# A change to a kernel

A Trainium2 kernel in Tile for eight cores. Each change is traced through the code before it is run; then its result is given, and at the end why.

## The inputs

From the reference program:

~~~python
kernel_name = 'mk_decoder_preln_d1_seqx_r4_b41b0b'
~~~

The reference program's inputs, by name, type and shape, before any split over the cores:

~~~text
x: bfloat16 [2, 512, 512]
ctx_2048: bfloat16 [2, 1024, 512]
L0_attn_Wq: bfloat16 [512, 512]
L0_attn_Wk: bfloat16 [512, 512]
L0_attn_Wv: bfloat16 [512, 512]
L0_attn_Wo: bfloat16 [512, 512]
L0_attn_gamma: bfloat16 [32]
L0_attn_beta: bfloat16 [32]
L0_xattn_Wq: bfloat16 [512, 512]
L0_xattn_bq: bfloat16 [512]
L0_xattn_Wkv: bfloat16 [512, 1024]
L0_xattn_bkv: bfloat16 [1024]
L0_xattn_Wp: bfloat16 [512, 512]
L0_xattn_bp: bfloat16 [512]
L0_ffn_gate_w: bfloat16 [8, 512]
L0_ffn_w1: bfloat16 [8, 352, 512]
L0_ffn_w2: bfloat16 [8, 352, 512]
L0_ffn_w3: bfloat16 [8, 512, 352]
L0_ffn_sw1: bfloat16 [704, 512]
L0_ffn_sw2: bfloat16 [704, 512]
L0_ffn_sw3: bfloat16 [512, 704]
~~~

## The kernel

This version passes the check below. Parts that the changes do not touch are left out, as marked.

~~~python
import math
import numpy as np
import ml_dtypes
import concourse.bass as bass
from concourse import mybir
F32 = mybir.dt.float32
BF = mybir.dt.bfloat16
U16 = mybir.dt.uint16
U8 = mybir.dt.uint8
I16 = mybir.dt.int16
AF = mybir.ActivationFunctionType
ALU = mybir.AluOpType
AX = mybir.AxisListType
ET = mybir.EngineType
GROUPS = [list(range(8))]
CORES = ("core_a", "core_b", "hbm")
LN255 = math.log(255.0)
QS = 1.0 / math.sqrt(32.0)
def input_shard_spec():
    return {
        "x": ("core_a", ("core_b", "hbm"), None),
        "ctx_2048": ("core_a", ("core_b", "hbm"), None),
        "L0_attn_Wq": (CORES, None),
        "L0_attn_Wk": (CORES, None),
        "L0_attn_Wv": (CORES, None),
        "L0_ffn_w1": (CORES, None, None),
        "L0_ffn_w2": (CORES, None, None),
        "L0_ffn_w3": (CORES, None, None),
    }
def _const_tables():
    p = np.arange(128)
    ident = np.eye(128)
    same = (p[:, None] // 32) == (p[None, :] // 32)
    cent = np.eye(128) - same / 32.0
    tri = (p[:, None] <= p[None, :]).astype(np.float64)
    bo = ((p[:, None] // 32) == np.arange(4)[None, :]) / 32.0
    rep = np.zeros((128, 128))
    rep[:32] = np.arange(32)[:, None] == (p[None, :] % 32)
    sel = np.zeros((8, 8, 128))
    for e in range(8):
        sel[e, e, :] = 1.0
    c = np.concatenate([ident, cent, rep, bo, tri], axis=1)
    return c.astype(ml_dtypes.bfloat16), sel.reshape(8, 1024).astype(ml_dtypes.bfloat16)
def kernel(tc, ins, outs):
    nc = tc.nc
    V, S, P, G, D = nc.vector, nc.scalar, nc.tensor, nc.gpsimd, nc.sync
    ctab, stab = _const_tables()
    cdram = nc.inline_tensor(ctab, name="ctab")
    sdram = nc.inline_tensor(stab, name="stab")
    def vcopy(out, in_):
        V.tensor_copy(out, in_)
    def scopy(out, in_):
        S.copy(out, in_)
    def exchange(cc, sem, out, in_, **pattern):
        inc = cc.remote_dma_broadcast_einops(out, in_, remote_sem=cc.sems[sem], **pattern)
        cc.wait_inc(cc.sems[sem], inc, acquire=[out])
    GATHER = dict(repeat="R p f -> S p R f")
    SWAP = dict(rearrange="R P S F -> S P R F")
    with (
        tc.sbuf_pool(name="w", bufs=1) as W,
        tc.sbuf_pool(name="wk", bufs=2) as K,
# ... lines 62 to 73 stand in the diff
            G.tensor_tensor(rs[:], rs[:], mhalf[:, 0:n], ALU.pow)
            return rs
        def ln_row(src, name):
            st = K.tile([128, 6], F32, name=name + "st", bufs=1)
            mv = K.tile([128, 2], F32, name=name + "mv", bufs=1)
# ... lines 79 to 84 stand in the diff
        VA = W.tile([128, 8, 2, 512], BF, name="VA", tag="VA")
        oA = W.tile([128, 8, 64], BF, name="oA")
        man = tc.manual_schedule(engines={ET.PE, ET.DVE, ET.Activation, ET.Pool, ET.SP})
        man.__enter__()
        col = tc.collective(
            replica_groups=GROUPS,
            shared_outs=[xnA[:], vamall[:], KT[:], VA[:], oA[:]],
# ... lines 92 to 110 stand in the diff
        brow = W.tile([1, 2048], BF, name="brow")
        cx = L.tile([128, 2, 512], BF, name="cx")
# ... lines 113 to 120 stand in the diff
        ch = (pid % 2) * 256
        mhalf = W.tile([128, 8], F32, name="mhalf")
        G.memset(mhalf[:], -0.5)
        warm = W.tile([128, 1], F32, name="warm")
        G.tensor_tensor(warm[:], mhalf[:, 0:1], mhalf[:, 0:1], ALU.mult)
        G.tensor_tensor(warm[:], warm[:], mhalf[:, 0:1], ALU.pow)
        ones = W.tile([1, 256], BF, name="ones")
        G.memset(ones[:], 1.0)
        wact = K.tile([1, 1], F32, name="wact", bufs=1)
        S.activation(wact[:], mhalf[0:1, 0:1], AF.Exp)
        mv, rs = ln_row(xown[:], "l1")
# ... lines 132 to 140 stand in the diff
        for i in range(4):
            P.transpose(ps[:, i, :], xn[:, i * 128 : (i + 1) * 128], ident)
        xnS = L.tile([128, 512], BF, name="xnS")
        vcopy(xnS[:], ps[:].rearrange("p a b -> p (a b)"))
        exchange(cc, 0, xnA[:], xnS[:], **GATHER)
        qz = W.tile([128, 16, 128], BF, name="qz")
# ... lines 147 to 159 stand in the diff
        wT = L.tile([128, 3, 4, 64], BF, name="wT")
        ps = pss()
        psv = ps[:].rearrange("p a (m c o) -> p (a m) c o", m=2, c=4)
        for m in range(3):
# ... lines 164 to 179 stand in the diff
        iv = K.tile([128, 2, 16], F32, name="iv", bufs=1)
        pks = []
        for c in range(2):
            pk = psb()
            pks.append(pk[:].rearrange("p (h d) -> p h d", d=32))
            P.matmul(pk[:], ones[:, 0:128], brow[:, 0:512], start=True, stop=False)
            for a in range(4):
                P.matmul(pk[:], cxT[:, a, c * 128 : (c + 1) * 128], wkv[:, a, 0:512], start=False, stop=a == 3)
            V.tensor_reduce(am[:, c, :], pks[c], AX.X, ALU.max, apply_absolute_value=True)
        V.tensor_scalar(am[:], am[:], 1.0 / 127.0, 1e-8, ALU.mult, ALU.max)
        V.reciprocal(iv[:], am[:])
        for c in range(2):
            V.tensor_tensor(kqi[:, c, :].rearrange("p (h d) -> p h d", d=32), pks[c], iv[:, c, :].unsqueeze(2).to_broadcast([128, 16, 32]), ALU.mult)
        ps = pss()
        for m in range(2):
            for c in range(4):
                for b in range(2):
# ... lines 197 to 235 stand in the diff
                P.matmul(pv[:, 16 * m + 4 * t : 16 * m + 4 * t + 4], sq[:, m, t * 128 : (t + 1) * 128], bo, start=True, stop=True)
        ve = L.tile([128, 2, 4, 4], F32, name="ve")
# ... lines 238 to 262 stand in the diff
            pvT = psb((128, 2, 256))
            for a in range(2):
                j = 2 * half + a
                P.matmul(pvT[:, a, :], brow[:, 512 + j * 128 : 640 + j * 128], ones[:], start=True, stop=False)
                for c in range(4):
# ... lines 268 to 302 stand in the diff
        V.tensor_scalar(vs[:], vs[:], 1.0 / 127.0, 1e-8, ALU.mult, ALU.max)
        V.reciprocal(vi[:], vs[:])
        vqi = L.tile([128, 4, 256], I16, name="vqi")
# ... lines 306 to 349 stand in the diff
            P.matmul(py[:], o1T[:, j, :], woT[:, j, :], start=False, stop=j == 3)
# ... lines 351 to 391 stand in the diff
        F = fpool.__enter__()
        FA = F.tile([128, 8, 5312], BF, name="FA")
        with tc.collective(replica_groups=GROUPS, shared_outs=[FA[:]], sems=1) as cc:
            exchange(cc, 0, FA[:], fsl[:], **GATHER)
        w12 = FA[:, :, 0:3520].rearrange("p r (m x) -> p r m x", m=2)
        w12m = w12[:, :, :, 0:1536].rearrange("p r m (c i) -> p r m c i", c=4)
        w12x = w12[:, :, :, 1536:1760].rearrange("p r m (c i) -> p r m c i", c=2)
        w3m = FA[:, :, 3520:5056].rearrange("p r (i c) -> p r i c", i=3)
        w3x = FA[0:112, :, 5056:5312]
# ... lines 401 to 407 stand in the diff
        def st_S(h, x):
            if h > 15:
                return
            r0, n = PIECES[x]
            ps = PS.tile([128, n, 256], F32, name=f"S{n}", tag=f"S{n}", bufs=SLOTS[n])
            for u in range(n // 2):
                P.matmul(ps[:, 2 * u : 2 * u + 2, :], qz[:, h, :], KT[:, r0 + 2 * u : r0 + 2 * u + 2, h // 4, :], start=True, stop=True)
            sp[h, x] = ps
        def st_red(h, x):
            if h > 15:
                return
            prev = mn.get(h)
            mn[h] = K.tile([128, 1], F32, name="mn", bufs=8)
            junk = K.tile([128, PIECES[x][1] * 256], BF, name="junk", bufs=1)
            V.tensor_scalar(
                junk[:], sp[h, x][:].rearrange("p a b -> p (a b)"), LN255, 3.0e38 if prev is None else prev[:], ALU.add, ALU.min, accum_out=mn[h][:]
            )
        def st_exp(h, x):
            if h not in es:
                es[h] = K.tile([128, 8, 256], U8, name="e", bufs=3)
            r0, n = PIECES[x]
            S.activation(es[h][:, r0 : r0 + n, :].rearrange("p a b -> p (a b)"), sp[h, x][:].rearrange("p a b -> p (a b)"), AF.Exp, bias=mn[h][:], scale=-1.0, accum_out=acc[:, h, x : x + 1])
        def st_T(h, half):
            if h < 0:
                return
            pt = PS.tile([128, 4, 128], BF, name="t", tag="t", bufs=1)
            for i in range(4):
                P.transpose(pt[:, i, :], es[h][:, 4 * half + i, :].bitcast(BF), ident)
            pts[h, half] = pt
        def st_ev(h, half, copy):
            if h < 0:
                return
            raw = K.tile([128, 4, 128], U16, name="raw", bufs=3)
            copy(raw[:], pts[h, half][:].bitcast(U16))
            raws[h, half] = raw
        def st_un(h, half):
            if h < 0:
                return
            rT = K.tile([128, 4, 2, 128], BF, name="rT", bufs=3)
            G.tensor_copy(rT[:], raws[h, half][:].bitcast(U8).rearrange("p r (q b) -> p r b q", b=2))
            rTs[h, half] = rT
        def st_PV(h, half):
            if h < 0:
                return
            for i in range(8):
                P.matmul(po[:, h * 32 : h * 32 + 32], rTs[h, half][:, i // 2, i % 2, :], VA[:, 4 * half + i // 2, i % 2, h * 32 : h * 32 + 32], start=half == FIRST and i == 0, stop=half != FIRST and i == 7)
        for x in (2, 0, 1):
# ... lines 455 to 460 stand in the diff
            st_red(h + 1, 2)
            st_S(h + 1, 0)
            st_ev(h - 1, 0, vcopy)
            st_un(h - 1, 0)
            st_exp(h, 1)
            st_red(h + 1, 0)
            st_PV(h - 1, 1)
            st_S(h + 1, 1)
            st_T(h, 1)
            st_exp(h, 2)
# ... lines 471 to 478 stand in the diff
        st_PV(15, 1)
        st_PV(15, 0)
        rsum = K.tile([128, 16], F32, name="rsum", bufs=1)
        V.tensor_reduce(rsum[:], acc[:], AX.X, ALU.add)
        V.reciprocal(rsum[:], rsum[:])
        o2 = W.tile([128, 512], BF, name="o2")
        V.tensor_tensor(
            o2[:].rearrange("p (h d) -> p h d", d=32),
            po[:].rearrange("p (h d) -> p h d", d=32),
            rsum[:].unsqueeze(2).to_broadcast([128, 16, 32]),
# ... lines 489 to 494 stand in the diff
        def pss(shape=(128, 2, 512), dt=F32):
            return PS.tile(list(shape), dt, name="s", tag="s", bufs=3)
        def pst(shape=(128, 8, 128), dt=BF):
            return PS.tile(list(shape), dt, name="t", tag="t", bufs=1)
        def pso(shape=(128, 512)):
            return PS.tile(list(shape), F32, name="o", tag="o", bufs=1)
        o2T = transpose4(o2[:], "o2T", vcopy, pst)
        py = pso()
        P.matmul(py[:], ones[:, 0:128], brow[:, 1536:2048], start=True, stop=False)
        for j in range(4):
            P.matmul(py[:], o2T[:, j, :], wp2[:, j, :], start=False, stop=j == 3)
        x2 = W.tile([128, 512], F32, name="x2")
        V.tensor_tensor(x2[:], py[:], x1[:], ALU.add)
        mv, rs = ln_row(x2[:], "l3")
        x3f = W.tile([128, 512], F32, name="x3f")
        xhl = W.tile([128, 2, 512], BF, name="xhl")
        V.tensor_scalar(xhl[:, 0, :], x2[:], mv[:, 0:1], rs[:], ALU.subtract, ALU.mult)
        V.tensor_scalar(x3f[:], x2[:], mv[:, 0:1], rs[:], ALU.subtract, ALU.mult)
        V.tensor_tensor(xhl[:, 1, :], x3f[:], xhl[:, 0, :], ALU.subtract)
        x3T = transpose4(xhl[:, 0, :], "x3T", vcopy, pst)
        x3L = transpose4(xhl[:, 1, :], "x3L", scopy, pst)
        pg = pso()
        for i in range(8):
            P.matmul(pg[:, 0:8], (x3T if i < 4 else x3L)[:, i % 4, :], gT[:, i % 4, :], start=i == 0, stop=i == 7)
        m8 = K.tile([128, 8], F32, name="m8", bufs=1)
        V.max(m8[:], pg[:, 0:8])
        nm = K.tile([128, 1], F32, name="nm", bufs=1)
        V.tensor_scalar(nm[:], m8[:, 0:1], -1.0, None, ALU.mult)
        pe = K.tile([128, 8], F32, name="pe", bufs=1)
        psm = K.tile([128, 1], F32, name="psm", bufs=1)
        S.activation(pe[:], pg[:, 0:8], AF.Exp, bias=nm[:], scale=1.0, accum_out=psm[:])
        V.reciprocal(psm[:], psm[:])
        comb = K.tile([128, 8], F32, name="comb", bufs=1)
        combh = K.tile([128, 8], BF, name="combh", bufs=1)
        V.tensor_scalar(comb[:], pg[:, 0:8], m8[:, 1:2], psm[:], ALU.is_ge, ALU.mult)
        V.tensor_tensor(combh[:], comb[:], pe[:], ALU.mult)
        ps = pst()
        P.transpose(ps[0:8, 0, :], combh[:], ident)
        combT = K.tile([8, 128], BF, name="combT", bufs=1)
        vcopy(combT[:], ps[0:8, 0, :])
        combB = K.tile([128, 8, 128], BF, name="combB", bufs=1)
        for half in range(2):
            pcb = PS.tile([128, 4, 128], F32, name="t", tag="t", bufs=1)
            for i in range(4):
                P.matmul(pcb[:, i, :], sel[:, 4 * half + i, :], combT[:], start=True, stop=True)
            scopy(combB[:, 4 * half : 4 * half + 4, :], pcb[:])
        hs = {}
        def ffn_h(e):
            ph = pss([128, 2, 512])
            for m in range(2):
                for ic in range(3):
                    for cc in range(4):
                        P.matmul(ph[:, m, ic * 128 : (ic + 1) * 128], w12m[:, e, m, cc, ic * 128 : (ic + 1) * 128], x3T[:, cc, :], start=cc == 0, stop=cc == 3)
            sl = K.tile([128, 384], BF, name="sl", bufs=2)
            S.activation(sl[:], ph[:, 0, 0:384], AF.Silu)
            hT = W.tile([128, 3, 128], BF, name=f"hT{e}")
            V.tensor_tensor(hT[:].rearrange("p a b -> p (a b)"), sl[:], ph[:, 1, 0:384], ALU.mult)
            V.tensor_tensor(hT[:, 0:2, :], hT[:, 0:2, :], combB[:, e, :].unsqueeze(1).to_broadcast([128, 2, 128]), ALU.mult)
            V.tensor_tensor(hT[0:96, 2, :], hT[0:96, 2, :], combB[0:96, e, :], ALU.mult)
            hs[e] = hT
        def ffn_hx():
            ph = pss([128, 2, 512])
            for m in range(2):
                for p in range(4):
                    for cc in range(4):
                        P.matmul(ph[0:112, m, p * 128 : (p + 1) * 128], w12x[:, 2 * p + cc // 2, m, cc % 2, :], x3T[:, cc, :], start=cc == 0, stop=cc == 3)
            sl = K.tile([112, 512], BF, name="slx", bufs=1)
            S.activation(sl[:], ph[0:112, 0, :], AF.Silu)
            hT = W.tile([112, 4, 128], BF, name="hTx")
            V.tensor_tensor(hT[:].rearrange("p a b -> p (a b)"), sl[:], ph[0:112, 1, :], ALU.mult)
            hs["x"] = hT
        oA2, oB2 = (W.tile([128, 8, 256], BF, name=f"oall{c}", tag=("KT", "VA")[c]) for c in range(2))
        x3 = W.tile([128, 2, 256], BF, name="x3")
        def ffn_y(c):
            py = pso((128, 256)) if c == 0 else PS.tile([128, 256], F32, name="t", tag="t", bufs=1)
            for p in range(4):
                P.matmul(py[:], hs["x"][:, p, :], w3x[:, 2 * p + c, :], start=p == 0, stop=False)
            for e in range(8):
                for ic in range(3):
                    P.matmul(py[:], hs[e][:, ic, :], w3m[:, e, ic, c * 256 : (c + 1) * 256], start=False, stop=e == 7 and ic == 2)
            V.tensor_tensor(x3[:, c, :], py[:], x2[:, c * 256 : (c + 1) * 256], ALU.add)
            o = (oA2, oB2)[c]
            exchange(cc, c, o[:], x3[:, c, :], **GATHER)
            D.dma_start(out=outs[0][:, :, c * 256 : (c + 1) * 256].rearrange("b (t p) c -> p (b t) c", p=128), in_=o[:])
        with tc.manual_schedule(engines={ET.PE}):
# ... lines 580 to 582 left out
            with tc.collective(replica_groups=GROUPS, shared_outs=[oA2[:], oB2[:]], sems=2) as cc:
                ffn_y(0)
                ffn_y(1)
        ppool.__exit__(None, None, None)
        fpool.__exit__(None, None, None)
~~~

## The check

Each version is built for the chip and then run in the instruction-level simulator with its race detector on. The run must end, and the outputs must be finite and agree with the reference within bounds. A version can fail by a data race, a semaphore race, a deadlock, NaN or inf, wrong values, a read of memory that it has not written, or a refusal by the build. The simulator fills memory that was never written with NaN and refuses most reads of bytes that still belong to an earlier tile. Tile gives a tile its slot at its first write; tiles of one tag take their slots in the order in which the code first writes them, while other ready work may be reordered; a deadlock over slots is found when the kernel is built.

## Change 1, to the kernel above

~~~diff
--- before.py
+++ after.py
@@ -62,12 +62,18 @@
     ):
         lpool = tc.sbuf_pool(name="L", bufs=1)
         L = lpool.__enter__()
+        xpool = tc.psum_pool(name="px", bufs=1)
+        PX = xpool.__enter__()
         ppool = tc.psum_pool(name="p1", bufs=1)
         PS = ppool.__enter__()
         def pss(shape=(128, 2, 512), dt=F32):
             return PS.tile(list(shape), dt, name="s", tag="s", bufs=2)
         def psb(shape=(128, 512), dt=F32):
-            return PS.tile(list(shape), dt, name="b", tag="b", bufs=4)
+            return PS.tile(list(shape), dt, name="b", tag="b", bufs=3)
+        def pst8():
+            return psb((128, 8, 128), BF)
+        def pso(shape=(128, 512)):
+            return PX.tile(list(shape), F32, name="o", tag="o", bufs=1)
         def rstd(mv, n, name):
             rs = K.tile([128, n], F32, name=name, bufs=1)
             V.tensor_scalar(rs[:], mv, 1e-5, None, ALU.add)
@@ -79,6 +85,13 @@
             V.bn_stats(st[:], src)
             V.bn_aggr(mv[:], st[:])
             return mv, rstd(mv[:, 1:2], 1, name + "rs")
+        def transpose4(src, name, copy, get):
+            ps = get()
+            for i in range(4):
+                P.transpose(ps[:, i, :], src[:, i * 128 : (i + 1) * 128], ident)
+            o = W.tile([128, 4, 128], BF, name=name)
+            copy(o[:], ps[:, 0:4, :])
+            return o
         xnA = L.tile([128, 8, 512], BF, name="xnA")
         vamall = W.tile([128, 8, 4], F32, name="vamall")
         KT = W.tile([128, 8, 4, 256], BF, name="KT", tag="KT")
@@ -92,19 +105,15 @@
             sems=5,
         )
         cc = col.__enter__()
-        def load_w(name, n, eng, pool):
-            t = pool.tile([128, 4, n], BF, name=name)
-            eng.dma_start(out=t[:], in_=ins[name][:, :].rearrange("(a p) c -> p a c", p=128))
-            return t
+        gb = W.tile([32, 2], BF, name="gb")
+        S.dma_start(out=gb[:, 0:1], in_=ins["L0_attn_gamma"][:].unsqueeze(1))
+        S.dma_start(out=gb[:, 1:2], in_=ins["L0_attn_beta"][:].unsqueeze(1))
         xown = W.tile([128, 512], BF, name="xown")
         D.dma_start(out=xown[:], in_=ins["x"][0])
         cons = W.tile([128, 516], BF, name="cons")
         S.dma_start(out=cons[:], in_=cdram[:, :])
         ident, cent, rep, bo = cons[:, 0:128], cons[:, 128:256], cons[:, 256:384], cons[:, 384:388]
         tri = cons[:, 388:516]
-        gb = W.tile([32, 2], BF, name="gb")
-        S.dma_start(out=gb[:, 0:1], in_=ins["L0_attn_gamma"][:].unsqueeze(1))
-        S.dma_start(out=gb[:, 1:2], in_=ins["L0_attn_beta"][:].unsqueeze(1))
         w64 = L.tile([64, 3, 512], BF, name="w64")
         for i, n in enumerate(("L0_attn_Wq", "L0_attn_Wk", "L0_attn_Wv")):
             S.dma_start(out=w64[:, i, :], in_=ins[n][:, :])
@@ -113,8 +122,8 @@
         D.dma_start(out=cx[:], in_=ins["ctx_2048"][0].rearrange("(a p) c -> p a c", p=128))
         wkv = L.tile([128, 4, 1024], BF, name="wkv")
         wkvd = ins["L0_xattn_Wkv"][:, :].rearrange("(a p) c -> p a c", p=128)
+        D.dma_start(out=brow[:, 0:1024], in_=ins["L0_xattn_bkv"][:].unsqueeze(0))
         D.dma_start(out=wkv[:, :, 0:512], in_=wkvd[:, :, 0:512])
-        D.dma_start(out=brow[:, 0:1024], in_=ins["L0_xattn_bkv"][:].unsqueeze(0))
         pid = D.partition_id()
         r32 = pid * 32
         rx = (pid // 2) * 112 + 256
@@ -132,9 +141,9 @@
         pb = psb()
         P.matmul(pb[:, 0:2], rep[0:32, :], gb[:], start=True, stop=True)
         gcol = W.tile([128, 2], F32, name="gcol")
-        vcopy(gcol[:], pb[:, 0:2])
         bcol = W.tile([128, 1], BF, name="bcol")
-        vcopy(bcol[:], pb[:, 1:2])
+        scopy(gcol[:], pb[:, 0:2])
+        scopy(bcol[:], pb[:, 1:2])
         xn = L.tile([128, 512], BF, name="xn")
         V.tensor_scalar(xn[:], xown[:], mv[:, 0:1], rs[:], ALU.subtract, ALU.mult)
         ps = psb((128, 4, 128), BF)
@@ -147,13 +156,39 @@
         G.memset(qz[:], 0.0)
         fsl = W.tile([128, 5312], BF, name="fsl")
         G.memset(fsl[96:128, 5056:5312], 0.0)
+        gate = K.tile([1, 8], BF, name="gate", bufs=1)
+        D.dma_start(out=gate[:], in_=xnS[0:1, 0:8])
+        def load_w(name, n, eng, pool):
+            t = pool.tile([128, 4, n], BF, name=name)
+            eng.dma_start(out=t[:], in_=ins[name][:, :].rearrange("(a p) c -> p a c", p=128))
+            return t
+        D.dma_start(out=wkv[:, :, 512:1024], in_=wkvd[:, :, 512:1024])
+        wo1n = load_w("L0_attn_Wo", 512, D, L)
+        wq2 = load_w("L0_xattn_Wq", 512, D, W)
+        D.dma_start(out=brow[:, 1024:1536], in_=ins["L0_xattn_bq"][:].unsqueeze(0))
+        f1n = L.tile([128, 3, 512], BF, name="f1n")
+        f2n = L.tile([128, 3, 512], BF, name="f2n")
+        f3n = L.tile([128, 4, 384], BF, name="f3n")
+        f1x = L.tile([112, 256], BF, name="f1x")
+        f2x = L.tile([112, 256], BF, name="f2x")
+        f3x = L.tile([128, 2, 112], BF, name="f3x")
+        for t, tx, a, b in ((f1n, f1x, "L0_ffn_w1", "L0_ffn_sw1"), (f2n, f2x, "L0_ffn_w2", "L0_ffn_sw2")):
+            D.dma_start(out=t[:, 0:2, :], in_=ins[a][0, 0:256, :].rearrange("(a p) c -> p a c", p=128))
+            D.dma_start(out=t[0:96, 2, :], in_=ins[a][0, 256:352, :])
+            D.dma_start(out=t[96:128, 2, :], in_=ins[b][bass.ds(r32, 32), :])
+            D.dma_start(out=tx[:], in_=ins[b][bass.ds(rx, 112), bass.ds(ch, 256)])
+        D.dma_start(out=f3n[:, :, 0:352], in_=ins["L0_ffn_w3"][0].rearrange("(a p) c -> p a c", p=128))
+        D.dma_start(out=f3n[:, :, 352:384], in_=ins["L0_ffn_sw3"][:, bass.ds(r32, 32)].rearrange("(a p) c -> p a c", p=128))
+        D.dma_start(out=f3x[:], in_=ins["L0_ffn_sw3"][bass.ds(ch, 256), bass.ds(rx, 112)].rearrange("(a p) c -> p a c", p=128))
+        wp2 = load_w("L0_xattn_Wp", 512, D, W)
+        D.dma_start(out=brow[:, 1536:2048], in_=ins["L0_xattn_bp"][:].unsqueeze(0))
+        gwn = W.tile([8, 512], BF, name="gwn")
+        D.dma_start(out=gwn[:], in_=ins["L0_ffn_gate_w"][:, :])
+        sel = W.tile([8, 8, 128], BF, name="sel")
+        D.dma_start(out=sel[:].rearrange("p a b -> p (a b)"), in_=sdram[:, :])
         V.tensor_scalar(w64[:, 0:2, :], w64[:, 0:2, :], gcol[0:64, 0:1], None, ALU.mult)
-        pb = psb()
-        P.matmul(pb[:, 0:1], cent, bcol[:], start=True, stop=True)
-        betac = W.tile([128, 1], F32, name="betac")
-        vcopy(betac[:], pb[:, 0:1])
         cxT = L.tile([128, 4, 256], BF, name="cxT")
-        ps = psb((128, 8, 128), BF)
+        ps = pst8()
         for i in range(8):
             P.transpose(ps[:, i, :], cx[:, i % 2, (i // 2) * 128 : (i // 2 + 1) * 128], ident)
         scopy(cxT[:].rearrange("p a (t b) -> p (a t) b", t=2), ps[:])
@@ -164,16 +199,10 @@
             for c in range(4):
                 P.matmul(psv[:, m, c, :], w64[:, m, c * 128 : (c + 1) * 128], (cent if m < 2 else ident)[0:64, 0:64], start=True, stop=True)
         scopy(wT[:], psv[:, 0:3, :, :])
-        S.dma_start(out=wkv[:, :, 512:1024], in_=wkvd[:, :, 512:1024])
-        wo1n = load_w("L0_attn_Wo", 512, S, L)
-        wq2 = load_w("L0_xattn_Wq", 512, S, W)
-        S.dma_start(out=brow[:, 1024:1536], in_=ins["L0_xattn_bq"][:].unsqueeze(0))
-        f1n = L.tile([128, 3, 512], BF, name="f1n")
-        f2n = L.tile([128, 3, 512], BF, name="f2n")
-        f3n = L.tile([128, 4, 384], BF, name="f3n")
-        f1x = L.tile([112, 256], BF, name="f1x")
-        f2x = L.tile([112, 256], BF, name="f2x")
-        f3x = L.tile([128, 2, 112], BF, name="f3x")
+        pb = psb()
+        P.matmul(pb[:, 0:1], cent, bcol[:], start=True, stop=True)
+        betac = W.tile([128, 1], F32, name="betac")
+        scopy(betac[:], pb[:, 0:1])
         kq = L.tile([128, 2, 512], BF, name="kq")
         kqi = L.tile([128, 2, 512], I16, name="kqi")
         am = K.tile([128, 2, 16], F32, name="am", bufs=1)
@@ -197,39 +226,50 @@
                     P.matmul(ps[64 * b : 64 * b + 64, m, :], wT[:, m, c, :], xnA[:, 4 * b : 4 * b + 4, c * 128 : (c + 1) * 128], start=c == 0, stop=c == 3)
         qkT = L.tile([128, 2, 512], BF, name="qkT")
         sq = L.tile([128, 2, 512], BF, name="sq")
-        for m in range(2):
-            S.activation(qkT[:, m, :], ps[:, m, :], AF.Identity, bias=betac[:], scale=1.0)
-            V.tensor_tensor(sq[:, m, :], qkT[:, m, :], qkT[:, m, :], ALU.mult)
-        pvv = psb()
+        S.activation(qkT[:, 0, :], ps[:, 0, :], AF.Identity, bias=betac[:], scale=1.0)
+        V.tensor_scalar(qkT[:, 1, :], ps[:, 1, :], betac[:], None, ALU.add)
+        pvv = pso()
         for blk in range(8):
             for c in range(4):
                 P.matmul(pvv[:, blk * 64 : blk * 64 + 64], xnA[:, blk, c * 128 : (c + 1) * 128], wT[:, 2, c, :], start=c == 0, stop=c == 3)
+        aTs, pss_of = [], {}
+        def scores(t):
+            n = 512 - 128 * t
+            aTs.append(L.tile([128, 4, n], BF, name=f"aT{t}"))
+            if t < 2:
+                pa, pc = pss(), pss()
+                out = [(pa if bh < 2 else pc)[:, bh % 2, 0:n] for bh in range(4)]
+                pss_of[t] = (pa[:, :, 0:n], pc[:, :, 0:n])
+            else:
+                pa = pss((128, 4, 256)) if t == 2 else psb((128, 4, 128))
+                out = [pa[:, bh, :] for bh in range(4)]
+                pss_of[t] = (pa[:],)
+            for bh in (0, 2, 1, 3):
+                r = slice(32 * bh, 32 * bh + 32)
+                P.matmul(out[bh], qkT[r, 1, t * 128 : (t + 1) * 128], qkT[r, 0, t * 128 : 512], start=True, stop=True)
+        def square(t, i):
+            m = len(pss_of[t])
+            S.activation(aTs[t][:, 4 // m * i : 4 // m * (i + 1), :], pss_of[t][i], AF.Square)
+        def causal(t):
+            m = aTs[t][:, :, 0:128]
+            V.tensor_tensor(m, m, tri.unsqueeze(1).to_broadcast([128, 4, 128]), ALU.mult)
+        def weighted(tq):
+            for b in range(2):
+                for h in range(2):
+                    c = (tq * 2 + h) * 33
+                    for t in range(tq + 1):
+                        P.matmul(pav[:, b, c : c + 33], aTs[t][:, 2 * b + h, (tq - t) * 128 : (tq - t + 1) * 128], vx[:, t, 2 * b + h, :], start=t == 0, stop=t == tq)
+        scores(0)
+        square(0, 0)
+        square(0, 1)
+        for m in range(2):
+            V.tensor_tensor(sq[:, m, :], qkT[:, m, :], qkT[:, m, :], ALU.mult)
         V.tensor_tensor(
             kq[:].rearrange("p c (h d) -> p (c h) d", d=32),
             kqi[:].rearrange("p c (h d) -> p (c h) d", d=32),
             am[:].rearrange("p a b -> p (a b)").unsqueeze(2).to_broadcast([128, 32, 32]),
             ALU.mult,
         )
-        aTs, pav = [], []
-        def scores(t):
-            n = 512 - 128 * t
-            aT = L.tile([128, 4, n], BF, name=f"aT{t}")
-            aTs.append(aT)
-            pa, pc = pss(), pss()
-            for bh in range(4):
-                r = slice(32 * bh, 32 * bh + 32)
-                P.matmul((pa if bh < 2 else pc)[:, bh % 2, 0:n], qkT[r, 1, t * 128 : (t + 1) * 128], qkT[r, 0, t * 128 : 512], start=True, stop=True)
-            S.activation(aT[:, 0:2, :], pa[:, :, 0:n], AF.Square)
-            S.activation(aT[:, 2:4, :], pc[:, :, 0:n], AF.Square)
-            V.tensor_tensor(aT[:, :, 0:128], aT[:, :, 0:128], tri.unsqueeze(1).to_broadcast([128, 4, 128]), ALU.mult)
-        def weighted(tq):
-            if not pav:
-                pav.extend((psb(), psb()))
-            for b in range(2):
-                for h in range(2):
-                    c = (tq * 2 + h) * 33
-                    for t in range(tq + 1):
-                        P.matmul(pav[b][:, c : c + 33], aTs[t][:, 2 * b + h, (tq - t) * 128 : (tq - t + 1) * 128], vx[:, t, 2 * b + h, :], start=t == 0, stop=t == tq)
         pv = psb()
         for m in range(2):
             for t in range(4):
@@ -238,25 +278,19 @@
         V.tensor_scalar(ve[:].rearrange("p a b c -> p (a b c)"), pv[:, 0:32], 1e-5, None, ALU.add)
         rkv = L.tile([128, 4, 4], F32, name="rkv")
         V.reciprocal(rkv[:], ve[:, 1, :, :])
-        den0 = L.tile([128, 4, 4], F32, name="den0")
-        V.tensor_scalar(den0[:], ve[:, 0, :, :], 32e-5, None, ALU.mult)
-        scores(0)
-        vx = L.tile([128, 4, 4, 33], BF, name="vx")
+        den0 = L.tile([128, 2, 4, 2], F32, name="den0")
         for b in range(2):
-            V.tensor_tensor(
-                vx[:, :, 2 * b : 2 * b + 2, 0:32],
-                pvv[:, 256 * b : 256 * b + 256].rearrange("p (t h d) -> p t h d", t=4, h=2),
-                rkv[:, :, 2 * b : 2 * b + 2].unsqueeze(3).to_broadcast([128, 4, 2, 32]),
-                ALU.mult,
-            )
-        vcopy(vx[:, :, :, 32:33], rkv[:].unsqueeze(3))
+            V.tensor_scalar(den0[:, b], ve[:, 0, :, 2 * b : 2 * b + 2], 32e-5, None, ALU.mult)
         ksl = W.tile([128, 4, 256], BF, name="ksl")
-        ps = psb((128, 8, 128), BF)
+        ps = pst8()
         for i in range(8):
             P.transpose(ps[:, i, :], kq[:, i % 2, (i // 2) * 128 : (i // 2 + 1) * 128], ident)
         vcopy(ksl[:].rearrange("p a (t b) -> p (a t) b", t=2), ps[:])
         exchange(cc, 2, KT[:].rearrange("p r a b -> p r (a b)"), ksl[:].rearrange("p a b -> p (a b)"), **GATHER)
         scores(1)
+        square(1, 0)
+        square(1, 1)
+        causal(0)
         vam = W.tile([128, 4], F32, name="vam")
         vT = L.tile([128, 4, 256], F32, name="vT")
         def values(half):
@@ -268,35 +302,35 @@
                     P.matmul(pvT[:, a, :], wkv[:, c, 512 + j * 128 : 640 + j * 128], cxT[:, c, :], start=False, stop=c == 3)
             V.tensor_reduce(vam[:, 2 * half : 2 * half + 2], pvT[:], AX.X, ALU.max, apply_absolute_value=True)
             S.copy(vT[:, 2 * half : 2 * half + 2, :], pvT[:])
+        vx = L.tile([128, 4, 4, 33], BF, name="vx")
+        for b in range(2):
+            V.tensor_tensor(
+                vx[:, :, 2 * b : 2 * b + 2, 0:32],
+                pvv[:, 256 * b : 256 * b + 256].rearrange("p (t h d) -> p t h d", t=4, h=2),
+                rkv[:, :, 2 * b : 2 * b + 2].unsqueeze(3).to_broadcast([128, 4, 2, 32]),
+                ALU.mult,
+            )
+        vcopy(vx[:, :, :, 32:33], rkv[:].unsqueeze(3))
         values(0)
         scores(2)
+        square(2, 0)
         values(1)
         exchange(cc, 1, vamall[:], vam[:], **GATHER)
         scores(3)
+        square(3, 0)
+        causal(1)
+        causal(2)
+        causal(3)
+        pav = pss()
         for tq in range(4):
             weighted(tq)
         o1 = L.tile([128, 2, 4, 2, 32], BF, name="o1")
-        for b in range(2):
-            pov = pav[b][:, 0:264].rearrange("p (t h d) -> p t h d", t=4, h=2)
-            den = K.tile([128, 4, 2], F32, name=f"den{b}", bufs=1)
-            V.tensor_tensor(den[:], pov[:, :, :, 32], den0[:, :, 2 * b : 2 * b + 2], ALU.add)
-            V.reciprocal(den[:], den[:])
-            V.tensor_tensor(o1[:, b], pov[:, :, :, 0:32], den[:].unsqueeze(3).to_broadcast([128, 4, 2, 32]), ALU.mult)
+        pov = pav[:, :, 0:264].rearrange("p a (x d) -> p a x d", d=33)
+        den = K.tile([128, 2, 8], F32, name="den", bufs=1)
+        V.tensor_tensor(den[:], pov[:, :, :, 32], den0[:].rearrange("p a t h -> p a (t h)"), ALU.add)
+        V.reciprocal(den[:], den[:])
+        V.tensor_tensor(o1[:].rearrange("p b t h d -> p b (t h) d"), pov[:, :, :, 0:32], den[:].unsqueeze(3).to_broadcast([128, 2, 8, 32]), ALU.mult)
         exchange(cc, 4, oA[:], o1[:].rearrange("p b t h d -> p (b t) (h d)"), **SWAP)
-        for t, tx, a, b in ((f1n, f1x, "L0_ffn_w1", "L0_ffn_sw1"), (f2n, f2x, "L0_ffn_w2", "L0_ffn_sw2")):
-            D.dma_start(out=t[:, 0:2, :], in_=ins[a][0, 0:256, :].rearrange("(a p) c -> p a c", p=128))
-            D.dma_start(out=t[0:96, 2, :], in_=ins[a][0, 256:352, :])
-            D.dma_start(out=t[96:128, 2, :], in_=ins[b][bass.ds(r32, 32), :])
-            D.dma_start(out=tx[:], in_=ins[b][bass.ds(rx, 112), bass.ds(ch, 256)])
-        D.dma_start(out=f3n[:, :, 0:352], in_=ins["L0_ffn_w3"][0].rearrange("(a p) c -> p a c", p=128))
-        D.dma_start(out=f3n[:, :, 352:384], in_=ins["L0_ffn_sw3"][:, bass.ds(r32, 32)].rearrange("(a p) c -> p a c", p=128))
-        D.dma_start(out=f3x[:], in_=ins["L0_ffn_sw3"][bass.ds(ch, 256), bass.ds(rx, 112)].rearrange("(a p) c -> p a c", p=128))
-        wp2 = load_w("L0_xattn_Wp", 512, D, W)
-        D.dma_start(out=brow[:, 1536:2048], in_=ins["L0_xattn_bp"][:].unsqueeze(0))
-        gwn = W.tile([8, 512], BF, name="gwn")
-        D.dma_start(out=gwn[:], in_=ins["L0_ffn_gate_w"][:, :])
-        sel = W.tile([8, 8, 128], BF, name="sel")
-        D.dma_start(out=sel[:].rearrange("p a b -> p (a b)"), in_=sdram[:, :])
         vs = K.tile([128, 4], F32, name="vs", bufs=1)
         vi = K.tile([128, 4], F32, name="vi", bufs=1)
         V.tensor_reduce(vs[:], vamall[:].rearrange("p r j -> p j r"), AX.X, ALU.max)
@@ -306,44 +340,38 @@
         vq = L.tile([128, 4, 256], BF, name="vq")
         for j in range(4):
             V.tensor_scalar(vqi[:, j, :], vT[:, j, :], vi[:, j : j + 1], None, ALU.mult)
+        for j in range(4):
             V.tensor_scalar(vq[:, j, :], vqi[:, j, :], vs[:, j : j + 1], None, ALU.mult)
-        vsl = W.tile([128, 2, 512], BF, name="vsl")
-        ps = psb((128, 8, 128), BF)
-        for i in range(8):
-            P.transpose(ps[:, i, :], vq[:, i % 4, bass.ds(i // 4, 128, step=2)], ident)
-        vcopy(vsl[:].rearrange("p c (j b) -> p (c j) b", j=4), ps[:])
-        exchange(cc, 3, VA[:].rearrange("p r a b -> p r (a b)"), vsl[:].rearrange("p a b -> p (a b)"), **GATHER)
-        col.__exit__(None, None, None)
         woT = W.tile([128, 4, 512], BF, name="woT")
-        ps = pss((128, 16, 128), BF)
-        for i in range(16):
-            P.transpose(ps[:, i, :], wo1n[:, i % 4, (i // 4) * 128 : (i // 4 + 1) * 128], ident)
-        scopy(woT[:].rearrange("p a (t b) -> p (a t) b", t=4), ps[:])
-        def ffn_w12(m):
+        for half in range(2):
+            ps = pst8()
+            for i in range(8):
+                P.transpose(ps[:, i, :], wo1n[:, i % 4, (2 * half + i // 4) * 128 : (2 * half + i // 4 + 1) * 128], ident)
+            scopy(woT[:, 2 * half : 2 * half + 2, :].rearrange("p a (t b) -> p (a t) b", t=4), ps[:])
+        def ffn_w12(m, copies):
             src, srx = ((f1n, f1x), (f2n, f2x))[m]
-            ps = pss((128, 16, 128), BF)
-            for i in range(12):
-                P.transpose(ps[:, i, :], src[:, i % 3, (i // 3) * 128 : (i // 3 + 1) * 128], ident)
-            for i in range(2):
-                P.transpose(ps[:, 12 + i, 0:112], srx[:, i * 128 : (i + 1) * 128], ident[0:112, 0:112])
-            scopy(fsl[:, 1760 * m : 1760 * m + 1536], ps[:, 0:12, :].rearrange("p a b -> p (a b)"))
-            scopy(fsl[:, 1760 * m + 1536 : 1760 * m + 1760].rearrange("p (a b) -> p a b", a=2), ps[:, 12:14, 0:112])
-        def ffn_w3():
-            ps = pss((128, 16, 128), BF)
-            for i in range(12):
-                P.transpose(ps[:, i, :], f3n[:, i % 4, (i // 4) * 128 : (i // 4 + 1) * 128], ident)
-            for i in range(2):
-                P.transpose(ps[0:112, 12 + i, :], f3x[:, i, :], ident)
-            scopy(fsl[:, 3520:5056], ps[:, 0:12, :].rearrange("p a b -> p (a b)"))
-            scopy(fsl[0:112, 5056:5312], ps[0:112, 12:14, :].rearrange("p a b -> p (a b)"))
-        def transpose4(src, name, copy, get):
-            ps = get((128, 8, 128), BF)
-            for i in range(4):
-                P.transpose(ps[:, i, :], src[:, i * 128 : (i + 1) * 128], ident)
-            o = W.tile([128, 4, 128], BF, name=name)
-            copy(o[:], ps[:, 0:4, :])
-            return o
-        o1T = transpose4(oA[:].rearrange("p a b -> p (a b)"), "o1T", vcopy, psb)
+            for half in range(2):
+                ps = pst8()
+                for i in range(6):
+                    P.transpose(ps[:, i, :], src[:, i % 3, (2 * half + i // 3) * 128 : (2 * half + i // 3 + 1) * 128], ident)
+                P.transpose(ps[:, 6, 0:112], srx[:, half * 128 : (half + 1) * 128], ident[0:112, 0:112])
+                o = 1760 * m + 768 * half
+                copies[half](fsl[:, o : o + 768], ps[:, 0:6, :].rearrange("p a b -> p (a b)"))
+                o = 1760 * m + 1536 + 112 * half
+                copies[half](fsl[:, o : o + 112], ps[:, 6, 0:112])
+        def ffn_w3(copies):
+            for half in range(2):
+                ps = pst8()
+                for i in range(6):
+                    j = 6 * half + i
+                    P.transpose(ps[:, i, :], f3n[:, j % 4, (j // 4) * 128 : (j // 4 + 1) * 128], ident)
+                P.transpose(ps[0:112, 6, :], f3x[:, half, :], ident)
+                o = 3520 + 768 * half
+                copies[half](fsl[:, o : o + 768], ps[:, 0:6, :].rearrange("p a b -> p (a b)"))
+                o = 5056 + 128 * half
+                copies[half](fsl[0:112, o : o + 128], ps[0:112, 6, :])
+        ffn_w12(0, (scopy, scopy))
+        o1T = transpose4(oA[:].rearrange("p a b -> p (a b)"), "o1T", vcopy, pst8)
         py = psb()
         P.matmul(py[:], ident, xown[:], start=True, stop=False)
         for j in range(4):
@@ -351,41 +379,47 @@
         mv, rs = ln_row(py[:], "l2")
         x1 = W.tile([128, 512], F32, name="x1")
         scopy(x1[:], py[:])
-        ffn_w12(0)
+        vsl = W.tile([128, 2, 512], BF, name="vsl")
+        ps = pst8()
+        for i in range(8):
+            P.transpose(ps[:, i, :], vq[:, i % 4, bass.ds(i // 4, 128, step=2)], ident)
+        scopy(vsl[:].rearrange("p c (j b) -> p (c j) b", j=4), ps[:])
+        exchange(cc, 3, VA[:].rearrange("p r a b -> p r (a b)"), vsl[:].rearrange("p a b -> p (a b)"), **GATHER)
+        col.__exit__(None, None, None)
         xn2 = W.tile([128, 512], BF, name="xn2")
-        V.tensor_scalar(xn2[:], py[:], mv[:, 0:1], rs[:], ALU.subtract, ALU.mult)
-        xn2T = transpose4(xn2[:], "xn2T", vcopy, psb)
-        pq = psb()
+        V.tensor_scalar(xn2[:], x1[:], mv[:, 0:1], rs[:], ALU.subtract, ALU.mult)
+        xn2T = transpose4(xn2[:], "xn2T", vcopy, pst8)
+        pq = pso()
         P.matmul(pq[:], ones[:, 0:128], brow[:, 1024:1536], start=True, stop=False)
         for a in range(4):
             P.matmul(pq[:], xn2T[:, a, :], wq2[:, a, :], start=False, stop=a == 3)
-        ffn_w12(1)
+        ffn_w12(1, (scopy, scopy))
+        ffn_w3((scopy, scopy))
+        gT = W.tile([128, 4, 8], BF, name="gT")
+        ps = pst8()
+        for a in range(4):
+            P.transpose(ps[:, a, 0:8], gwn[:, a * 128 : (a + 1) * 128], ident[0:8, 0:8])
+        scopy(gT[:], ps[:, 0:4, 0:8])
         pqv = pq[:].rearrange("p (h d) -> p h d", d=32)
         qam = K.tile([128, 16], F32, name="qam", bufs=1)
         qiv = K.tile([128, 16], F32, name="qiv", bufs=1)
         qqi = W.tile([128, 16, 32], I16, name="qqi")
         qn = W.tile([128, 16, 32], BF, name="qn")
+        qzv = qz[:].rearrange("p (j g) q -> p j g q", g=4)
         V.tensor_reduce(qam[:], pqv, AX.X, ALU.max, apply_absolute_value=True)
         V.tensor_scalar(qam[:], qam[:], QS / 127.0, 1e-8, ALU.mult, ALU.max)
         V.reciprocal(qiv[:], qam[:])
         V.tensor_scalar(qiv[:], qiv[:], -QS, None, ALU.mult)
-        qzv = qz[:].rearrange("p (j g) q -> p j g q", g=4)
-        ps = psb((128, 8, 128), BF)
-        for a, b in ((0, 4), (4, 16)):
+        def queries(a, b, get):
             V.tensor_tensor(qqi[:, a:b, :], pqv[:, a:b, :], qiv[:, a:b].unsqueeze(2).to_broadcast([128, b - a, 32]), ALU.mult)
             V.tensor_tensor(qn[:, a:b, :], qqi[:, a:b, :], qam[:, a:b].unsqueeze(2).to_broadcast([128, b - a, 32]), ALU.mult)
-            ps = psb((128, 8, 128), BF)
+            ps = get()
             for i in range(a // 4, b // 4):
-                P.transpose(ps[:, i, :], qn[:, 4 * i : 4 * i + 4, :].rearrange("p h d -> p (h d)"), ident)
+                P.transpose(ps[:, i - a // 4, :], qn[:, 4 * i : 4 * i + 4, :].rearrange("p h d -> p (h d)"), ident)
             for g in range(4):
                 r = slice(32 * g, 32 * g + 32)
-                (vcopy if g < 2 else scopy)(qzv[r, a // 4 : b // 4, g, :], ps[r, a // 4 : b // 4, :])
-        ffn_w3()
-        gT = W.tile([128, 4, 8], BF, name="gT")
-        ps = psb((128, 8, 128), BF)
-        for a in range(4):
-            P.transpose(ps[:, a, 0:8], gwn[:, a * 128 : (a + 1) * 128], ident[0:8, 0:8])
-        scopy(gT[:], ps[:, 0:4, 0:8])
+                (vcopy if g < 2 else scopy)(qzv[r, a // 4 : b // 4, g, :], ps[r, 0 : (b - a) // 4, :])
+        queries(0, 4, pst8)
         ppool.__exit__(None, None, None)
         lpool.__exit__(None, None, None)
         fpool = tc.sbuf_pool(name="F", bufs=1)
@@ -401,7 +435,6 @@
         ppool = tc.psum_pool(name="p2", bufs=1)
         PS = ppool.__enter__()
         acc = W.tile([128, 16, 3], F32, name="acc")
-        po = PS.tile([128, 512], F32, name="o", tag="o", bufs=1)
         PIECES = ((4, 2), (6, 2), (0, 4))
         SLOTS, FIRST = {2: 2, 4: 2}, 1
         sp, mn, es, rTs, pts, raws = {}, {}, {}, {}, {}, {}
@@ -455,6 +488,8 @@
             st_S(0, x)
             st_red(0, x)
         st_S(1, 2)
+        queries(4, 16, lambda: PS.tile([128, 4, 128], BF, name="t", tag="t", bufs=1))
+        po = pso()
         for h in range(16):
             st_exp(h, 0)
             st_T(h - 1, 0)
@@ -471,8 +506,8 @@
             st_red(h + 1, 1)
             st_ev(h, 1, scopy)
             st_un(h, 1)
+            st_S(h + 2, 2)
             st_PV(h - 1, 0)
-            st_S(h + 2, 2)
         st_T(15, 0)
         st_ev(15, 0, vcopy)
         st_un(15, 0)
@@ -489,6 +524,7 @@
             ALU.mult,
         )
         ppool.__exit__(None, None, None)
+        xpool.__exit__(None, None, None)
         man.__exit__(None, None, None)
         ppool = tc.psum_pool(name="p3", bufs=1)
         PS = ppool.__enter__()
~~~

### Trace

1. The hunks in order.
 - Pools: new PSUM pool `px` (tag "o", 1 slot), `psb` 4 to 3 slots, new `pst8` and `pso`; `transpose4` moves up.
 - Loads: `gb` goes first on the scalar queue, and `brow[:, 0:1024]` goes before `wkv`.
 - `gcol` and `bcol` are copied by ScalarE.
 - A `gate` DMA is added, and the weight loads move to the sync queue behind it.
 - `betac` moves after `wT`.
 - `scores` splits into `scores`/`square`/`causal`, with new PSUM shapes for t = 2, 3; `pvv` moves to `px`.
 - `den0` is relaid as [128,2,4,2], and `vx` is built later.
 - `pav` becomes one two-bank tile, and `o1` is divided once.
 - FFN and `woT` transposes go through one-bank halves; `vsl` and exchange 3 move after `x1`.
 - `pq` goes to `px`; `queries(4, 16, ...)` runs in phase two; `po` goes to `px`.
 - `st_S(h + 2, 2)` swaps with `st_PV`; `xpool` exits after p2.

2. PSUM space. Phase one: "s" is 2 × 4096 B = 4 banks, "b" 3 banks, "o" 1 bank, so 8. Phase two: S2 2 × 2048 B = 2 banks, S4 2 × 4096 B = 4 banks, "t" 1, "o" 1, so 8. Phase three opens after `xpool.__exit__`: 6 + 1 + 1 = 8. It fits exactly. Among PSUM pools the exits are last-in first-out. `lpool` exits while `px` is open, but it is an SBUF pool.

3. New loads. `gate` reads `xnS[0:1, 0:8]`, written above by `vcopy(xnS[:], ...)`. Could the sync queue wait forever? `xnS` needs `xown`, `cons` and the l1 statistics, whose loads are issued earlier, so no cycle appears. `r32`, `rx` and `ch` are computed before the loads. `load_w` is defined before its first call. `gate` adds 16 data bytes, so no SBUF sum is needed.

4. Early constants. `betac` uses `bcol`, written by `scopy(bcol[:], pb[:, 1:2])` earlier in the text. `w64` is scaled by `gcol`, also written first. `rep[0:32, :]` and `gb` are loaded before use. ScalarE may read PSUM.

5. Tag "s" by hand: `wT` takes slot 0, the q/k projection slot 1. `scores(0)` takes `pa` = 0 after `scopy(wT...)` and `pc` = 1 after the two `qkT` writes. `scores(1)` takes both after `square(0, 0)` and `square(0, 1)`. `scores(2)` takes one after `square(1, 0)`; `pav` takes the other after `square(1, 1)`. Every release precedes the next taker in code order. The slots close.

6. Tag "b" with three slots: `pk` for c = 0 and c = 1 hold two until the `kqi` multiplies, and no third holder is needed in between. Later `pv`, the `ksl` transpose, two `pvT` and the t = 3 score tile each have their readers before the slot is needed again. `py` stays until `scopy(x1[:], py[:])`, leaving two slots. No slot cycle is found.

7. Which banks do the score matmuls write, and from which rows of the array? `r = slice(32 * bh, 32 * bh + 32)` gives K = 32 operands at partitions 0, 32, 64, 96. They are four distinct row tiles. The output has 128 partitions, so all four quadrants are written each time.
 - t = 0, 1: `out = [(pa if bh < 2 else pc)[:, bh % 2, 0:n] ...]`. The middle index steps 512 × 4 = 2048 B, so bh 0, 1, 2, 3 lie in four different banks.
 - t = 2: `pss((128, 4, 256))`. Each bh is 256 × 4 = 1024 B. bh 0 and 1 share the first bank, bh 2 and 3 the second.
 - t = 3: `psb((128, 4, 128))`. Each bh is 512 B, so all four share one bank.

8. Does anything order those writes? At t = 3 the four matmuls are adjacent: rows 0, then 64, then 32, then 96, N = 128, with no other instruction between. The Trainium skill's TensorE page says matmuls on different row groups run concurrently, starting about 4 ns apart, each finishing in program order; that end order does not keep their writes apart in time. Its PSUM page says different row tiles may not access the same PSUM bank at the same time, that software must synchronise them, and that two such writes into one bank × quadrant raise the collision error or give wrong sums. Tile gives two TensorE instructions queue order only, which does not cover different row tiles in one bank. The code has no wait between bh = 0 and bh = 2. Disjoint columns do not help, since the conflict is by bank and quadrant.

9. Can the order `(0, 2, 1, 3)` rescue t = 2? The banks go first, second, first, second. bh 0 and bh 1 are separated by one issue only, while each streams 256 columns, about 107 ns at the full clock. They overlap as well. At t = 3 the order has no effect, because there is one bank. The replaced code kept `pa[:, :, 0:n]` and `pc[:, :, 0:n]` for every t, one bank per row tile; that separation has gone. This is a PSUM bank conflict between unordered writes.

10. `pav`: head blocks are 33 columns at `c = (tq * 2 + h) * 33`, last c = 231, ending at 264. Each group's t loop finishes before the next `start`, so the cleared bits harm no open sum. `den0` in (b, t, h) order matches `pov`'s x = 2·tq + h. The division has one PSUM input. These close.

11. FFN halves: for half = 1, i = 5, the old index 11 gave a = 2, column block 3; the new one gives 5 % 3 = 2 and 2 + 5 // 3 = 3, landing at 768 + 5·128 = 1408. w3 half 1 starts at 3520 + 768 = 4288 and ends at 5056. The extras end at 1760 and 5312. All bytes of `fsl` are covered, with the zeroed corner written by `G.memset`. `woT` halves match in the same way.

12. Exchange 3 now follows the read of `oA`; that read is guarded by `acquire=[out]` of exchange 4, and semaphore indices 0 to 4 stay distinct. `xn2` reads `x1`, written just above.

13. `queries(4, 16, ...)`: i runs 1 to 3, writing `ps[:, 0..2]`, copied to qz heads 4 to 15. Before it only heads 0 and 1 are read. `pq` stays in `px` until these reads; `po = pso()` is first written in `st_PV(0, 1)` at h = 1. `queries` uses the "t" slot before `st_T(0, 1)`. The swapped `st_S(h + 2, 2)` needs the S4 slot freed by `st_exp(h, 2)` in the same trip. No cycle is seen.

14. Weighing: space, slots, layouts and exchange order close. What remains is the score writes of t = 2 and, more certainly, t = 3: adjacent row tiles with no ordering into one bank, reached before any output is formed. The doubt is whether the check's detector counts row-tile writes of one engine. The forecast is a failure by a PSUM bank conflict at the shared-bank `scores` matmuls.

Verdict before the run: it fails with a data race (chance of passing: 36 in 100).

### Result

The version failed with a data race.

~~~text
concourse.bass_interp.WorkerRaceCondition: Worker process crashed during simulation: 1 (exit code 1), 2 (exit code 1), 3 (exit code 1), 4 (exit code 1), 5 (exit code 1), 6 (exit code 1), 7 (exit code 1), 8 (exit code 1)
Worker 1 raised bass_rust.PsumBankConflict: PSUM bank conflict (core 0): PE WRITE(s_385) and the earlier PE WRITE(s_385) both use PSUM bank 4, partitions 0-31, and nothing orders them: the earlier instruction is PE instruction #238 and engine PE is only synchronized with PE instructions through #214. PSUM collision: two Tensor Engine matmuls from different row tiles (stationary operands at SBUF partitions 0 and 32, tiling mode 32x128) write the same PSUM bank quadrant (partitions 0-127 and 0-127) without ordering. The PE array runs different row tiles of one tiling mode concurrently; on trn2 t [cut]
Prior Instruction I-386 :  PE Matmult wait:S[Activation_88]>=10 out=[dt.float32@s_385_set:[[1024, 128], [1, 256]]] in=[dt.bfloat16@qkT_277_set+256:[[1024, 32], [1, 256]], dt.bfloat16@qkT_277_set+768:[[1024, 32], [1, 128]]] start_tensor_calc=True stop_tensor_calc=True tile_size=(32, 128) tile_position=(0, 0) ldweights=False  layer=timed_kernel
Current Instruction I-388 :  PE Matmult out=[dt.float32@s_385_set+256:[[1024, 128], [1, 256]]] in=[dt.bfloat16@qkT_277_set+33024:[[1024, 32], [1, 256]], dt.bfloat16@qkT_277_set+33536:[[1024, 32], [1, 128]]] start_tensor_calc=True stop_tensor_calc=True tile_size=(32, 128) tile_position=(32, 0) ldweights=False  layer=timed_kernel
Prior Instruction Traceback:
File "kernel.py", line 315, in kernel
scores(2)
File "kernel.py", line 249, in scores
P.matmul(out[bh], qkT[r, 1, t * 128 : (t + 1) * 128], qkT[r, 0, t * 128 : 512], start=True, stop=True)
~~~

## Trying a fix

Steps 7 to 9 found it. In the message, I-386 (partition 0, offset 0) and I-388 (partition 32, offset 256) are bh 0 and 1 of `scores(2)`, both in bank 4 of `s_385`; PE #238 is ordered only through #214. The `t == 3` tile has the same slip.

~~~diff
--- before.py
+++ after.py
@@ -237,12 +237,7 @@
             n = 512 - 128 * t
             aTs.append(L.tile([128, 4, n], BF, name=f"aT{t}"))
-            if t < 2:
-                pa, pc = pss(), pss()
-                out = [(pa if bh < 2 else pc)[:, bh % 2, 0:n] for bh in range(4)]
-                pss_of[t] = (pa[:, :, 0:n], pc[:, :, 0:n])
-            else:
-                pa = pss((128, 4, 256)) if t == 2 else psb((128, 4, 128))
-                out = [pa[:, bh, :] for bh in range(4)]
-                pss_of[t] = (pa[:],)
+            pa, pc = pss(), pss()
+            out = [(pa if bh < 2 else pc)[:, bh % 2, 0:n] for bh in range(4)]
+            pss_of[t] = (pa[:, :, 0:n], pc[:, :, 0:n])
             for bh in (0, 2, 1, 3):
                 r = slice(32 * bh, 32 * bh + 32)
@@ -315,8 +310,10 @@
         scores(2)
         square(2, 0)
+        square(2, 1)
         values(1)
         exchange(cc, 1, vamall[:], vam[:], **GATHER)
         scores(3)
         square(3, 0)
+        square(3, 1)
         causal(1)
         causal(2)
~~~

Every `scores(t)` now writes bh 0 to 3 into four banks, and each reuse of an "s" slot waits for a `square` read. Both slots are freed by `square(t, 0)` and `square(t, 1)` before `scores(t + 1)` or `pav` takes one; the eight-bank total stays, and "b" loses a holder. The added squares fill the other half of `aT2` and `aT3`. The main risk is a fault in the later, never-run phases that the first one hid. Chance of passing: 82 in 100.

The patched version passed the check.

The pass confirms that separate banks per row tile clear the reported conflict and that later phases meet the check; no chip ran the patched version. The patch cures the fault but gives up the compact score tiles for t = 2 and t = 3, with one Square each. `scores(3)` now needs both "s" slots, so it waits for both squares of t = 2, which a "b" tile did not require. No other printed place needs this repair. Two sentences of the try need correcting. The "s" slots that `scores(0)` takes are freed by `scopy(wT[:], ...)` and the two `qkT` reads, not by a `square`. In the message, #238 is the earlier write itself, and it is engine PE that is synchronised only through #214.

## Why change 1 failed

The deciding rule is on the Trainium skill's PSUM page: different row tiles must not write one bank at once, and software must order them. Before the change `(pa if bh < 2 else pc)[:, bh % 2, 0:n]` gave each head its own bank at every t. On hardware that page records the collision error, as measured, at 4 or more fp32 columns per matmul and silently wrong sums at 1 or 2; the matmuls of `scores(2)` write 256 and those of `scores(3)` 128.

The trace in hindsight. Steps 7 to 9 decided it, and they hold. The first result settles step 14's doubt whether the detector counts two writes of one engine: it does. Step 14 called t = 3 the more certain case; the message names `scores(2)`, which is issued first, and the `scores(3)` conflict was never reported by a run. The failing version was built and reached the simulator, and a deadlock over slots is found at the build, so that run bears out the slot claims of steps 2, 5, 6 and 13. The FFN halves (step 11) and the values of `queries` (step 13) come after `scores(2)` in the code and were not tested by the failing run. The patched version keeps those lines unchanged and passed, though its `scores(2)` and `scores(3)` each take two "s" tiles and its t = 3 scores no "b" tile.

To carry over. When a change moves the PSUM outputs of matmuls from different row tiles of one tiling mode, compute each output's byte offset and check that no two row tiles share a 2 KiB bank and quadrant without a wait or an explicit drain between them.
